# A change to a kernel

A Trainium2 kernel in raw Bass for eight cores. Each change is traced through the code before it is run; then its result is given, and at the end why.

## The inputs

From the reference program:

~~~python
kernel_name = 'mk_prb_d1_jaxref_1024_6a1c0f'
def setup_inputs(seed: int = 0):
    np.random.seed(seed)
    _w = jnp.asarray
    def _L0_attn_setup():
        import math
        import jax, jax.numpy as jnp
        import numpy as np
        H = 16
        def get_alibi_slopes(n):
            def pow2_slopes(n):
                start = 2 ** (-2 ** (-(math.log2(n) - 3)))
                return [start * start ** i for i in range(n)]
            if math.log2(n).is_integer():
                return pow2_slopes(n)
            c = 2 ** math.floor(math.log2(n))
            return pow2_slopes(c) + get_alibi_slopes(2 * c)[0::2][:n - c]
        def alibi_bias(num_heads, L, dtype=jnp.float32):
            slopes = jnp.asarray(get_alibi_slopes(num_heads), dtype=dtype)
            pos = jnp.arange(L)
            rel = (pos[None, :] - pos[:, None]).astype(dtype)
            bias = slopes[:, None, None] * rel[None, :, :]
            causal = pos[None, :] <= pos[:, None]
            return jnp.where(causal[None, :, :], bias, -jnp.inf)
        key = jax.random.key(seed)
        ks = jax.random.split(key, 4)
        D = 1024
        B, L = (2, 2048)
        s_in = 1.0 / math.sqrt(D)
        return {'x': jax.random.normal(ks[0], (B, L, D), dtype=jnp.float32), 'w_in': jax.random.normal(ks[1], (D, 3 * D), dtype=jnp.float32) * s_in, 'b_in': jnp.zeros((3 * D,), dtype=jnp.float32), 'w_out': jax.random.normal(ks[2], (D, D), dtype=jnp.float32) * s_in, 'b_out': jnp.zeros((D,), dtype=jnp.float32)}
    _L0_attn_in = _L0_attn_setup()
    def _L0_ffn_setup():
        import jax, jax.numpy as jnp
        import numpy as np
        HIDDEN = 1024
        INNER = 4096
        def _weight_quant(w):
            scale = 1.0 / jnp.clip(jnp.mean(jnp.abs(w)), 1e-05)
            wq = jnp.clip(jnp.round(w * scale), -1.0, 1.0) / scale
            return w + jax.lax.stop_gradient(wq - w)
        def _act_quant(x):
            scale = 127.0 / jnp.clip(jnp.max(jnp.abs(x), axis=-1, keepdims=True), 1e-05)
            xq = jnp.clip(jnp.round(x * scale), -128.0, 127.0) / scale
            return x + jax.lax.stop_gradient(xq - x)
        def _bitlinear(x, w):
            return jnp.einsum('bsi,oi->bso', _act_quant(x), _weight_quant(w))
        key = jax.random.key(seed)
        k0, k1, k2, k3 = jax.random.split(key, 4)
        x = jax.random.normal(k0, (4, 2048, HIDDEN), dtype=jnp.float32)
        w_gate = jax.random.normal(k1, (INNER, HIDDEN), dtype=jnp.float32) / np.sqrt(HIDDEN)
        w_up = jax.random.normal(k2, (INNER, HIDDEN), dtype=jnp.float32) / np.sqrt(HIDDEN)
        w_down = jax.random.normal(k3, (HIDDEN, INNER), dtype=jnp.float32) / np.sqrt(INNER)
        return {'x': x, 'w_gate': w_gate, 'w_up': w_up, 'w_down': w_down}
    _L0_ffn_in = _L0_ffn_setup()
    _d = {
        "L0_attn_x": _L0_attn_in["x"],
        "L0_attn_w_in": _L0_attn_in["w_in"],
        "L0_attn_b_in": _L0_attn_in["b_in"],
        "L0_attn_w_out": _L0_attn_in["w_out"],
        "L0_attn_b_out": _L0_attn_in["b_out"],
        "L0_ffn_w_gate": _L0_ffn_in["w_gate"],
        "L0_ffn_w_up": _L0_ffn_in["w_up"],
        "L0_ffn_w_down": _L0_ffn_in["w_down"],
    }
    _x0 = _d["L0_attn_x"]
    _d["L0_attn_x"] = jax.random.normal(jax.random.fold_in(jax.random.key(seed), 1), (8, 2048, 1024), dtype=_x0.dtype)
    del _x0
    return _d
~~~

## The kernel

This version passes the check below. Parts that the changes do not touch are left out, as marked.

~~~python
import contextlib
import numpy as np
import ml_dtypes
import concourse.bass as bass
import concourse.mybir as mybir
from concourse.bass_utils import run_bass_kernel_spmd
BFNP = ml_dtypes.bfloat16
F32 = mybir.dt.float32
BF16 = mybir.dt.bfloat16
F8 = mybir.dt.float8e4
AF = mybir.ActivationFunctionType
ALU = mybir.AluOpType
AX = mybir.AxisListType
L, D, H, DH, INNER = 2048, 1024, 16, 64, 4096
NT, ND, NO = L // 128, D // 128, INNER // 128
NB = 6
LAG = 12
MAGIC = float(np.float32(1.5 * 2 ** 23))
EPS = 1e-5
SLOPES = [2.0 ** (-(h + 1) * 0.5) for h in range(H)]
GWH = [128, 256, 256, 512, 512] + [512] * 11
WTH = [127.0 + 45.0 / s for s in SLOPES]
SBANK = {0: (2, 3), 1: (4, 5)}
SEQ = [0, 7, 1, 6, 2, 5, 3, 4]
def head(s, loc):
    return 2 * SEQ[s] + loc
PBANK = (6, 7)
def attn_plan(h, qh):
    gw, W = GWH[h], WTH[h]
    steps = []
    for j in (2 * qh, 2 * qh + 1):
        for ki in range(4 * j + 4):
            k0 = 128 * ki
            exps, mask = [], None
            for qg0 in range(512 * j, 512 * j + 512, gw):
                if qg0 + gw > k0 and qg0 - k0 <= W:
                    exps.append((max(qg0, k0), qg0 + gw, qg0 - k0))
                    if k0 >= qg0:
# ... lines 39 to 47 left out
PLAN = {(h, qh): attn_plan(h, qh) for h in range(H) for qh in range(2)}
EB_COLS = {}
# ... lines 50 to 54 left out
N_EB = len(EB_COLS)
LN_ABS = 16
def chunk_order():
    order = [("abs", 0, r) for r in range(32)]
    for c in range(32):
        order += [("code", 0, c), ("abs", 1, c)]
    order += [("code", 1, c) for c in range(32)]
    order += [("abs", 2, r) for r in range(32)]
    order += [("code", 2, c) for c in range(32)]
    return order
CHUNKS = chunk_order()
CHUNK_N = {chunk: n for n, chunk in enumerate(CHUNKS)}
N_ATTN = CHUNK_N[("abs", 2, 0)]
def attn_units():
    groups = [[("abs", 0, r)] for r in range(LN_ABS, 32)]
    groups += [[("mean", 0)]]
    groups += [[("code", 0, c), ("abs", 1, c)] for c in range(32)]
    groups += [[("mean", 1)]]
    groups += [[("code", 1, c)] for c in range(32)]
    return groups
def attn_order():
# ... lines 76 to 81 left out
    def proj(s):
        nonlocal projs
        order.append(("proj", s, projs // 2, projs % 2))
        projs += 1
    def pv(s, qh, key):
        for loc in range(2):
            if key in PLAN[(head(s, loc), qh)]:
                order.append(("pv", s, qh, loc) + key)
        for loc in range(2):
            st = PLAN[(head(s, loc), qh)].get(key)
            if st is not None and st["last"]:
                if key[0] % 2 == 0:
                    while norm and norm[0][1][1] <= 2 * s + qh - 2:
                        order.append(norm.pop(0)[1])
                order.append(("evac", s, loc, key[0]))
    def spent(s, qh, key):
        us = 0.35
        for loc in range(2):
            st = PLAN[(head(s, loc), qh)].get(key)
            if st is not None:
                us += sum(0.17 + 0.00083 * (q1 - q0) for q0, q1, _ in st["exps"])
        return us
    for s in range(8):
# ... lines 105 to 107 left out
        for qh in range(2):
            keys = keyss[(s, qh)]
            for si, key in enumerate(keys):
# ... lines 111 to 114 left out
                now += spent(s, qh, key)
                while s < 7 and projs < (16 * done) // total:
                    proj(s + 1)
                while norm and norm[0][0] <= now:
                    order.append(norm.pop(0)[1])
                while unit < min(len(units), len(units) * step // (every - 12)):
                    if units[unit][0][0] == "mean" and projs % 2 == 1:
                        proj(s + 1)
                    order.extend(units[unit])
# ... lines 124 to 137 left out
ORDER = attn_order()
# ... lines 139 to 156 left out
AT = step_counts()
def make_consts():
    kl = np.arange(128, dtype=np.float64)
    eb = np.zeros((128, N_EB), dtype=np.float32)
    for (h, delta), c in EB_COLS.items():
        eb[:, c] = (SLOPES[h] * (kl - delta - GWH[h] / 2)).astype(np.float32)
    m01 = (np.arange(128)[:, None] <= np.arange(128)[None, :]).astype(BFNP)
    return eb, m01, np.eye(128).astype(BFNP)
class Sig:
    def __init__(self, sem):
        self.sem = sem
        self.n = 0
    def inc(self, ins, by=1):
        ins.then_inc(self.sem, by)
        self.n += by
    def settled(self, e):
        e.wait_ge(self.sem, self.n)
class Kernel:
# ... lines 175 to 206 left out
    def memory(self):
        nc = self.nc
        ar = nc.alloc_sbuf_tensor("ar", [128, 106144], BF16)
        def b(off, cols, parts=128):
            return ar[0:parts, off:off + cols]
        def f(off, cols, parts=128):
            return ar[0:parts, off:off + 2 * cols].bitcast(F32)
# ... lines 214 to 235 left out
        A = (o + 2560 + 15) // 16 * 16
        X = A + 16384
        V = X + 16384
        WO = V + 16640
        QK = WO + 8192
        WK = QK + 8192
        PB = WK + 4096
        OU = PB + 3072
        RB = OU + 8192
        WB = RB + 4096
        WS = WB + 2048 * NB
# ... lines 247 to 249 left out
        self.junk = b(WS + 4096, 1024)
        self.wv = b(A, 8192)
        self.xt = [f(A + 8192 + 2048 * i, 1024) for i in range(4)]
        self.xn = [f(OU + 2048 * i, 1024) for i in range(2)]
        self.ident = b(PB, 128)
        self.xb = [b(RB + 1024 * i, 1024) for i in range(2)]
        self.nb = [b(RB + 2048 + 1024 * i, 1024) for i in range(2)]
        self.xnfm = b(X, 16384)
        self.afm = [b(A + 2048 * c, 2048) for c in range(ND)]
        self.wo = b(WO, 8192)
        self.v_sb = b(V, NT * 1040)
        self.q_fm = [b(QK + 4096 * i, 2048) for i in range(2)]
        self.k_fm = [b(QK + 2048 + 4096 * i, 2048) for i in range(2)]
        self.wqk = [b(WK + 2048 * i, 2048) for i in range(2)]
        self.p_sb = [[b(PB + 1536 * l + 512 * i, 512) for i in range(3)] for l in range(2)]
        self.o_un = [f(OU + 4096 * l, 2048, 65) for l in range(2)]
        self.rbc = [f(RB + 2048 * l, 1024, 64) for l in range(2)]
        self.oacc = [f(QK + 2048 * i, 1024) for i in range(4)]
        self.mg = b(X, 16384)
        self.mu = b(V, 16384)
        self.md = b(A, 16384)
        self.h2 = [f(WO, 4096), f(QK, 4096)]
        self.n2b = [b(WK + 2048 * i, 2048) for i in range(2)]
        self.nT = [b(PB + 1024 * i, 1024) for i in range(3)]
        self.n2T = [b(OU + 4096 * i, 4096) for i in range(2)]
        self.acc = [f(WB + 2048 * i, 1024) for i in range(2)]
        self.xr = [f(WB + 8192 + 2048 * i, 1024) for i in range(2)]
        self.ys = [f(WB + 4096 + 2048 * i, 1024) for i in range(2)]
        self.P = [nc.alloc_psum_tensor(f"pb{i}", [128, 512], F32) for i in range(8)]
    def signals(self):
        def sems(names):
            return {n: self.stack.enter_context(self.nc.semaphore(n)) for n in names.split()}
        self.d = sems("d_const d_bqk d_bias d_wv d_wo d_wqk0 d_wqk1 d_x0 d_x1 d_x2 d_x3 d_id d_n0 d_n1 "
                      "d_w0 d_w1 d_w2 d_w3 d_w4 d_w5 d_code0 d_code1 d_code2 d_code3 d_sums0 d_sums1 d_rec d_rbc d_mgT d_muT d_mdT "
                      "d_acc0 d_acc1 d_acc2 d_acc3 d_nT0 d_nT1 d_nT2 d_n2s0 d_n2s1 d_n2T0 d_n2T1 "
                      "d_res0 d_res1 d_y0 d_y1")
        self.pe = sems("pe_xT pe_v pe_qk pe_score pe_pv pe_wsum pe_wbc pe_out pe_gate pe_up pe_down")
        self.act = sems("act_sqrt act_xn act_y act_vout act_exp act_abs act_out act_silu")
        self.dve = sems("dve_own dve_xT dve_var dve_rstd dve_amax dve_qs dve_nb dve_qk dve_mask dve_evac dve_recip dve_norm "
                        "dve_wsum dve_wrec dve_wsv dve_code dve_out dve_dq dve_h dve_n2b dve_y")
        self.gp = sems("gp_xb")
    def chunk_read(self, e, n):
        kind, w, i = CHUNKS[n]
        if kind == "abs":
            e.wait_ge(self.act["act_abs"], 32 * w + i + 1)
        else:
            e.wait_ge(self.dve["dve_code"], 32 * w + i + 1)
    def chunk_landed(self, e, n):
        e.wait_ge(self.d["d_w%d" % (n % NB)], 16 * (n // NB + 1))
    def sync(self, e):
        self.loaded = self.stored = 0
        xv = self.x.rearrange("(t p) d -> t p d", p=128)
        e.dma_start(out=self.ident, in_=self.c_id[:]).then_inc(self.d["d_id"], 16)
        for t in range(4):
            e.dma_start(out=self.xt[t], in_=xv[t]).then_inc(self.d["d_x%d" % t], 16)
        e.dma_start(out=self.eb, in_=self.c_eb[:]).then_inc(self.d["d_const"], 16)
        e.dma_start(out=self.m01, in_=self.c_m01[:]).then_inc(self.d["d_const"], 16)
        for t in range(NT):
            if 2 <= t < NT - 2:
                e.wait_ge(self.dve["dve_nb"], t - 1)
                e.dma_start(out=self.xt[(t + 2) % 4], in_=xv[t + 2]).then_inc(self.d["d_x%d" % ((t + 2) % 4)], 16)
            self.sp_loads(e, min(t + 1, LN_ABS))
        self.sp_loads(e, N_ATTN)
        e.wait_ge(self.pe["pe_qk"], 64)
        self.sp_codes_stored(e, 64)
        e.dma_start(out=self.mg.rearrange("p (c t) -> p c t", c=4),
                    in_=self.s_mg.rearrange("t (c p) -> t c p", c=4), transpose=True).then_inc(self.d["d_mgT"], 16)
        self.sp_loads(e, N_ATTN + NB)
        e.wait_ge(self.pe["pe_pv"], self.N_PV)
        e.dma_start(out=self.mu.rearrange("p (c t) -> p c t", c=4),
                    in_=self.s_mu.rearrange("t (c p) -> t c p", c=4), transpose=True).then_inc(self.d["d_muT"], 16)
        e.wait_ge(self.d["d_n0"], 16 * 8)
        e.wait_ge(self.d["d_n1"], 16 * 8)
        for t in range(3):
            self.sp_nT(e, t)
        av = self.s_acc.rearrange("(t p) d -> t p d", p=128)
        for t in range(NT + LAG - 1):
            if t < 3:
                self.sp_loads(e, N_ATTN + 8 * (t + 2))
            elif t < 11:
                self.sp_loads(e, N_ATTN + 32 + 4 * (t - 2))
            if t + 3 < NT:
                self.sp_nT(e, t + 3)
            if t in (5, 7, 9, 11):
                k = (t - 5) // 2
                if k == 0:
                    e.wait_ge(self.pe["pe_out"], 32)
                self.sp_codes_stored(e, 64 + 8 * (k + 1))
                e.dma_start(out=self.md.rearrange("p (c t) -> p c t", c=16)[:, 4 * k:4 * k + 4, :],
                            in_=self.s_md[:, 512 * k:512 * k + 512].rearrange("t (c p) -> t c p", c=4),
                            transpose=True).then_inc(self.d["d_mdT"], 16)
            s = t - LAG + 1
            if s >= 0:
                par = s % 2
                e.wait_ge(self.d["d_n2s0"], 16 * (s + 1))
                e.wait_ge(self.d["d_n2s1"], 16 * (s + 1))
                if s >= 2:
                    e.wait_ge(self.pe["pe_down"], 2 * (s - 1))
                e.dma_start(out=self.n2T[par].rearrange("p (c t) -> p c t", c=NO),
                            in_=self.s_n2[128 * s:128 * s + 128, :].rearrange("t (c p) -> t c p", c=NO),
                            transpose=True).then_inc(self.d["d_n2T%d" % par], 16)
                if s < 2:
                    e.wait_ge(self.dve["dve_code"], 96)
                    for i in range(4):
                        e.wait_ge(self.d["d_acc%d" % i], 16 * 4)
                else:
                    e.wait_ge(self.dve["dve_y"], 2 * (s - 1))
                e.dma_start(out=self.acc[par], in_=av[s]).then_inc(self.d["d_res%d" % par], 16)
                e.dma_start(out=self.xr[par], in_=xv[s]).then_inc(self.d["d_res%d" % par], 16)
    def sp_loads(self, e, upto):
        for n in range(self.loaded, upto):
            if n >= NB:
                self.chunk_read(e, n - NB)
                kind, w, c = CHUNKS[n - NB]
                if kind == "code":
                    self.sp_codes(e, 32 * w + c + 1)
            _, w, c = CHUNKS[n]
            src = self.wsrc[w][c] if w < 2 else self.wsrc[w][c // 8, c % 8]
            e.dma_start(out=self.wqb[n % NB], in_=src).then_inc(self.d["d_w%d" % (n % NB)], 16)
        self.loaded = upto
    def sp_codes(self, e, upto):
        for done in range(self.stored, upto):
            w, c = divmod(done, 32)
            e.wait_ge(self.dve["dve_code"], done + 1)
            e.dma_start(out=self.wdst[w][c] if w < 2 else self.wdst[w][c // 8, c % 8],
                        in_=self.wqm[done % 4]).then_inc(self.d["d_code%d" % (done % 4)], 16)
        self.stored = max(self.stored, upto)
    def sp_codes_stored(self, e, n):
        self.sp_codes(e, n)
        for i in range(4):
            e.wait_ge(self.d["d_code%d" % i], 4 * n)
    def sp_nT(self, e, t):
        if t >= 3:
            e.wait_ge(self.pe["pe_up"], 8 * (t - 2))
        e.dma_start(out=self.nT[t % 3].rearrange("p (c t) -> p c t", c=ND),
                    in_=self.s_n[128 * t:128 * t + 128, :].rearrange("t (c p) -> t c p", c=ND),
                    transpose=True).then_inc(self.d["d_nT%d" % (t % 3)], 16)
    def tensor(self, e):
        e.wait_ge(self.d["d_id"], 16)
        e.wait_ge(self.dve["dve_own"], 1)
        self.pe_xT(e, 0)
        e.wait_ge(self.d["d_bias"], 32)
        for t in range(NT):
            if t + 1 < NT:
                self.pe_xT(e, t + 1)
            e.wait_ge(self.dve["dve_xT"], t + 1)
            for half in range(2):
                k = 2 * t + half
                if t == 0:
                    e.wait_ge(self.d["d_wv"], 16 * (half + 1))
                if k >= 4:
                    e.wait_ge(self.act["act_vout"], k - 3)
                for c in range(ND):
                    e.matmul(self.P[k % 4][:], self.xnfm[:, 2048 * c + 128 * t:2048 * c + 128 * t + 128],
                             self.wv[:, 1024 * c + 512 * half:1024 * c + 512 * half + 512],
                             start=(c == 0), stop=False)
                e.matmul(self.P[k % 4][:], self.ones_row, self.bv_row[0:1, 512 * half:512 * half + 512],
                         start=False, stop=True).then_inc(self.pe["pe_v"], 1)
            if t % 4 == 3:
                for half in range(4):
                    self.pe_proj(e, 0, t // 2 - 1 + half // 2, half % 2)
        e.wait_ge(self.act["act_vout"], 2 * NT)
        e.wait_ge(self.d["d_const"], 32)
        for ev in ORDER:
            if ev[0] == "proj":
                self.pe_proj(e, *ev[1:])
            elif ev[0] == "score":
                self.pe_score(e, ev[1:])
            elif ev[0] == "pv":
                self.pe_pv(e, ev[1:])
            elif ev[0] == "mean":
                self.pe_mean(e, ev[1])
        e.wait_ge(self.d["d_wo"], 16)
        e.wait_ge(self.act["act_exp"], self.N_EXP)
        for t in range(NT):
            if t % 8 == 0:
                e.wait_ge(self.dve["dve_norm"], 30 if t == 0 else 32)
            for half in range(2):
                k = 2 * t + half
                if t >= 2:
                    e.wait_ge((self.act["act_out"], self.dve["dve_out"])[half], t - 1)
                for c in range(ND):
                    e.matmul(self.P[2 + k % 4][:], self.afm[c][:, 128 * t:128 * t + 128],
                             self.wo[:, 1024 * c + 512 * half:1024 * c + 512 * half + 512],
                             start=(c == 0), stop=False)
                e.matmul(self.P[2 + k % 4][:], self.ones_row, self.bo_row[0:1, 512 * half:512 * half + 512],
                         start=False, stop=True).then_inc(self.pe["pe_out"], 1)
        mg = self.mg.bitcast(F8).rearrange("p (c t o) -> p c o t", c=4, o=2)
        mu = self.mu.bitcast(F8).rearrange("p (c t o) -> p c o t", c=4, o=2)
        md = self.md.bitcast(F8).rearrange("p (c t o) -> p c o t", c=16, o=2)
        for t in range(NT + LAG):
            if t < NT:
                e.wait_ge(self.d["d_nT%d" % (t % 3)], 16 * (t // 3 + 1))
                for codes, sem, landed in ((mg, "pe_gate", "d_mgT"), (mu, "pe_up", "d_muT")):
                    if t == 0:
                        e.wait_ge(self.d[landed], 16)
                    for oc in range(8):
                        g = 16 * t + oc + (0 if sem == "pe_gate" else 8)
                        self.pe_ring(e, g)
                        for c in range(ND):
                            ins = e.matmul(self.P[g % 6][:], self.nT[t % 3][:, 128 * c:128 * c + 128],
                                           codes[:, c // 2, c % 2, 512 * oc:512 * oc + 512],
                                           start=(c == 0), stop=(c == ND - 1))
                        ins.then_inc(self.pe[sem], 1)
                        if t == 4 and sem == "pe_gate" and oc == 0:
                            self.pe_sum(e, 2)
                        if t == 4 and sem == "pe_gate" and oc == 6:
                            self.pe_bcast(e, 2)
            s = t - LAG
            if s >= 0:
                if s == 0:
                    e.wait_ge(self.d["d_mdT"], 64)
                    e.wait_ge(self.dve["dve_wsv"], 3)
                e.wait_ge(self.d["d_n2T%d" % (s % 2)], 16 * (s // 2 + 1))
                for half in range(2):
                    if s >= 1:
                        e.wait_ge(self.dve["dve_y"], 2 * s - 1 + half)
                    for c in range(NO):
                        ins = e.matmul(self.P[6 + half][:], self.n2T[s % 2][:, 128 * c:128 * c + 128],
                                       md[:, c // 2, c % 2, 512 * half:512 * half + 512],
                                       start=(c == 0), stop=(c == NO - 1))
                    ins.then_inc(self.pe["pe_down"], 1)
    def pe_xT(self, e, t):
        e.wait_ge(self.gp["gp_xb"], t + 1)
        if t >= 2:
            e.wait_ge(self.dve["dve_xT"], t - 1)
        bank = self.P[4 + t % 2][:].bitcast(BF16)
        for c in range(ND):
            ins = e.transpose(bank[:, 128 * c:128 * c + 128], self.xb[t % 2][:, 128 * c:128 * c + 128], self.ident)
        ins.then_inc(self.pe["pe_xT"], 1)
    def pe_ring(self, e, g):
        if g < 6:
            e.wait_ge(self.act["act_out"], NT)
            e.wait_ge(self.dve["dve_out"], NT)
            return
        t, i = divmod(g - 6, 16)
        if i < 8:
            e.wait_ge(self.act["act_silu"], 8 * t + i + 1)
        else:
            e.wait_ge(self.dve["dve_h"], 8 * t + i - 7)
    def pe_sum(self, e, w):
        e.wait_ge(self.dve["dve_wsum"], w + 1)
        e.matmul(self.P[7][0:1, 0:1], self.accs[:, 32:33], self.ones_col, start=True, stop=True).then_inc(self.pe["pe_wsum"], 1)
    def pe_bcast(self, e, w):
        e.wait_ge(self.dve["dve_wrec"], w + 1)
        e.matmul(self.P[7][0:128, 2:4], self.ones_row128[0:1, :], self.accs[0:1, 33:35],
                 start=True, stop=True).then_inc(self.pe["pe_wbc"], 1)
    def pe_mean(self, e, w):
        e.wait_ge(self.dve["dve_qk"], self.qk_before[w])
        self.pe_sum(e, w)
        self.pe_bcast(e, w)
    def pe_proj(self, e, hp, k, half):
        g = 8 * hp + k
        tc, qk = divmod(k, 2)
        if half == 0:
            if k == 0:
                e.wait_ge(self.d["d_wqk%d" % (hp % 2)], 32 * (hp // 2 + 1))
            if g >= 2:
                e.wait_ge(self.dve["dve_qk"], g - 1)
            if qk == 1 and self.wbc_before.get((hp, k), 0):
                e.wait_ge(self.dve["dve_wsv"], self.wbc_before[(hp, k)])
        for c in range(4 * half, 4 * half + 4):
            ins = e.matmul(self.P[PBANK[qk]][:], self.wqk[hp % 2][:, 1024 * qk + 128 * c:1024 * qk + 128 * c + 128],
                           self.xnfm[:, 2048 * c + 512 * tc:2048 * c + 512 * tc + 512],
                           start=(c == 0), stop=(c == ND - 1))
        if half == 1:
            ins.then_inc(self.pe["pe_qk"], 1)
    def pe_score(self, e, key):
        hp, qh, loc, j, ki = key
        st = PLAN[(head(hp, loc), qh)][(j, ki)]
        at = AT[key]
        if j == 0 and ki == 0:
            e.wait_ge(self.dve["dve_qk"], 8 * hp + 8)
        if self.exp_of_bank[key]:
            e.wait_ge(self.act["act_exp"], self.exp_of_bank[key])
        a, z = st["wlo"], st["whi"]
        e.matmul(self.P[at["bank"]][0:128, 0:z - a],
                 self.k_fm[hp % 2][64 * loc:64 * loc + 64, 128 * ki:128 * ki + 128],
                 self.q_fm[hp % 2][64 * loc:64 * loc + 64, a:z],
                 start=True, stop=True, tile_position=(64 * loc, 0)).then_inc(self.pe["pe_score"], 1)
    def pe_pv(self, e, key):
        hp, qh, loc, j, ki = key
        st = PLAN[(head(hp, loc), qh)][(j, ki)]
        at = AT[key]
        e.wait_ge(self.act["act_exp"], at["exp"])
        if at["mask"]:
            e.wait_ge(self.dve["dve_mask"], at["mask"])
        if st["first"] and self.evac_of_bank[key]:
            e.wait_ge(self.dve["dve_evac"], self.evac_of_bank[key])
        h = head(hp, loc)
        a, z = st["wlo"] - 512 * j, st["whi"] - 512 * j
        e.matmul(self.P[loc][0:65, a:z], self.v_sb[:, 1040 * ki + 65 * h:1040 * ki + 65 * h + 65],
                 self.p_sb[loc][at["ring"]][:, a:z], start=st["first"], stop=st["last"],
                 skip_group_check=True).then_inc(self.pe["pe_pv"], 1)
    def scalar(self, e):
        e.wait_ge(self.dve["dve_own"], 1)
        for i in range(NT + 3):
            if i < NT:
                e.wait_ge(self.dve["dve_var"], i + 1)
                e.activation(out=self.rstd[:, i:i + 1], in_=self.var[:, i:i + 1], func=AF.Sqrt).then_inc(self.act["act_sqrt"], 1)
            if 1 <= i <= NT:
                t = i - 1
                e.wait_ge(self.dve["dve_qs"], t + 1)
                e.wait_ge(self.act["act_xn"], t + 1)
                e.activation(out=self.xt[t % 4], in_=self.xn[t % 2], func=AF.Identity,
                             scale=self.qs[:, t:t + 1], bias=self.magic).then_inc(self.act["act_y"], 1)
            if i >= 3:
                t = i - 3
                for half in range(2):
                    k = 2 * t + half
                    o = 1040 * t + 520 * half
                    e.wait_ge(self.pe["pe_v"], k + 1)
                    e.copy(out=self.v_sb[:, o:o + 520].rearrange("p (h d) -> p h d", d=65)[:, :, 0:64],
                           in_=self.P[k % 4][:].rearrange("p (h d) -> p h d", d=64)).then_inc(self.act["act_vout"], 1)
            if i < NT:
                e.wait_ge(self.dve["dve_rstd"], i + 1)
                if i >= 2:
                    e.wait_ge(self.dve["dve_amax"], i - 1)
                    e.wait_ge(self.gp["gp_xb"], i - 1)
                    e.wait_ge(self.act["act_y"], i - 1)
                e.activation(out=self.xn[i % 2], in_=self.xt[i % 4], func=AF.Identity,
                             scale=self.rstd[:, i:i + 1], bias=self.shift[:, i:i + 1]).then_inc(self.act["act_xn"], 1)
            if 1 <= i <= LN_ABS:
                self.act_abs(e, 0, i - 1)
        for ev in ORDER:
            if ev[0] == "score":
                self.act_exp(e, ev[1:])
            elif ev[0] == "abs":
                self.act_abs(e, ev[1], ev[2])
        e.wait_ge(self.pe["pe_score"], self.N_EXP)
        av = self.s_acc.rearrange("(t p) d -> t p d", p=128)
        for t in range(NT + 1):
            if t < NT:
                if t >= 4:
                    e.wait_ge(self.d["d_acc%d" % (t % 4)], 16 * (t // 4))
                e.wait_ge(self.pe["pe_out"], 2 * t + 1)
                e.copy(out=self.oacc[t % 4][:, 0:512], in_=self.P[2 + 2 * (t % 2)][:]).then_inc(self.act["act_out"], 1)
            if t > 0:
                e.wait_ge(self.act["act_out"], t)
                e.wait_ge(self.dve["dve_out"], t)
                e.dma_start(out=av[t - 1], in_=self.oacc[(t - 1) % 4]).then_inc(self.d["d_acc%d" % ((t - 1) % 4)], 16)
        e.wait_ge(self.dve["dve_dq"], 1)
        for t in range(NT):
            if t == 1:
                for i in range(4):
                    e.wait_ge(self.d["d_acc%d" % i], 16 * 4)
            if t >= 2:
                e.wait_ge(self.dve["dve_n2b"], 2 * (t - 1))
            for oc in range(8):
                e.wait_ge(self.pe["pe_gate"], 8 * t + oc + 1)
                e.activation(out=self.h2[t % 2][:, 512 * oc:512 * oc + 512], in_=self.P[(16 * t + oc) % 6][:], func=AF.Silu,
                             scale=self.dqg[:, t:t + 1]).then_inc(self.act["act_silu"], 1)
                if t < 4:
                    self.act_abs(e, 2, 8 * t + oc)
    def act_abs(self, e, w, r):
        n = CHUNK_N[("abs", w, r)]
        self.chunk_landed(e, n)
        if r == 0 and w > 0:
            e.wait_ge(self.dve["dve_wsum"], w)
        if w + r > 0:
            e.wait_ge(self.act["act_abs"], 32 * w + r)
        e.activation(out=self.junk, in_=self.wqb[n % NB], func=AF.Abs,
                     accum_out=self.accs[:, r:r + 1]).then_inc(self.act["act_abs"], 1)
    def act_exp(self, e, key):
        hp, qh, loc, j, ki = key
        st = PLAN[(head(hp, loc), qh)][(j, ki)]
        at = AT[key]
        h = head(hp, loc)
        e.wait_ge(self.pe["pe_score"], at["score"])
        if self.pv_of_buffer[key]:
            e.wait_ge(self.pe["pe_pv"], self.pv_of_buffer[key])
        for q0, q1, delta in st["exps"]:
            col = EB_COLS[(h, delta)]
            ins = e.activation(out=self.p_sb[loc][at["ring"]][:, q0 - 512 * j:q1 - 512 * j],
                               in_=self.P[at["bank"]][0:128, q0 - st["wlo"]:q1 - st["wlo"]],
                               func=AF.Exp, bias=self.eb[:, col:col + 1])
        ins.then_inc(self.act["act_exp"], 1)
    def vector(self, e):
        own = self.own = Sig(self.dve["dve_own"])
        e.memset(self.magic, MAGIC)
        e.memset(self.qscale, 0.125)
        e.memset(self.ones_col, 1.0)
        e.memset(self.ones_row128, 1.0)
        e.memset(self.v_sb.rearrange("p (h d) -> p h d", d=65)[:, :, 64:65], 1.0)
        own.inc(e.memset(self.ones_row, 1.0))
        for i in range(NT + 2):
            if i < NT:
                self.dve_stats(e, i)
            if 1 <= i <= NT:
                self.dve_amax(e, i - 1)
            if i < NT:
                self.dve_rstd(e, i)
            if 1 <= i <= NT:
                t = i - 1
                e.wait_ge(self.pe["pe_xT"], t + 1)
                e.tensor_copy(out=self.xnfm.rearrange("p (c t) -> p c t", c=ND)[:, :, 128 * t:128 * t + 128],
                              in_=self.P[4 + t % 2][:].bitcast(BF16).rearrange("p (c t) -> p c t", c=ND)).then_inc(self.dve["dve_xT"], 1)
            if i >= 2:
                t = i - 2
                e.wait_ge(self.act["act_y"], t + 1)
                if t >= 2:
                    e.wait_ge(self.d["d_n%d" % (t % 2)], 16 * (t // 2))
                e.tensor_scalar(out=self.nb[t % 2].rearrange("t (c o p) -> t c o p", c=4, o=2),
                                in0=self.xt[t % 4].rearrange("t (c p o) -> t c o p", c=4, o=2), scalar1=MAGIC, scalar2=None,
                                op0=ALU.subtract).then_inc(self.dve["dve_nb"], 1)
            if i == 5:
                e.wait_ge(self.d["d_bqk"], 32)
                own.inc(e.tensor_scalar_mul(out=self.b_qk[:, 0:8], in0=self.b_qk[:, 0:8], scalar1=0.125))
                own.settled(e)
            if i >= 6 and i % 4 == 2:
                self.dve_qk(e, 0, i // 2 - 3)
                self.dve_qk(e, 0, i // 2 - 2)
        self.dve_qk(e, 0, 6)
        self.dve_qk(e, 0, 7)
        for ev in ORDER:
            if ev[0] == "score":
                self.dve_mask(e, ev[1:])
            elif ev[0] == "proj":
                if ev[3] == 1:
                    self.dve_qk(e, ev[1], ev[2])
            elif ev[0] == "evac":
                _, hp, loc, j = ev
                e.wait_ge(self.pe["pe_pv"], self.pv_of_evac[ev])
                i = 2 * hp + j // 2
                if i >= 2:
                    e.wait_ge(self.dve["dve_norm"], 2 * (i - 1))
                e.tensor_copy(out=self.o_un[loc][:, 512 * j:512 * j + 512],
                              in_=self.P[loc][0:65, :]).then_inc(self.dve["dve_evac"], 1)
            elif ev[0] == "nrec":
                self.dve_nrec(e, ev[1])
            elif ev[0] == "nmul":
                self.dve_nmul(e, ev[1], ev[2])
            elif ev[0] == "mean":
                self.dve_sum(e, ev[1])
                self.dve_mean(e, ev[1])
            elif ev[0] == "code":
                self.dve_code(e, ev[1], ev[2])
        for t in range(NT):
            if t >= 4:
                e.wait_ge(self.d["d_acc%d" % (t % 4)], 16 * (t // 4))
            e.wait_ge(self.pe["pe_out"], 2 * t + 2)
            e.tensor_copy(out=self.oacc[t % 4][:, 512:1024], in_=self.P[3 + 2 * (t % 2)][:]).then_inc(self.dve["dve_out"], 1)
            if t == 1:
                self.dve_nrec(e, 15)
            if t in (5, 6):
                self.dve_nmul(e, 15, t - 5)
        own.inc(e.tensor_scalar(out=self.dqg, in0=self.dq1, scalar1=self.mav[0], scalar2=None, op0=ALU.mult))
        own.inc(e.tensor_scalar(out=self.dqu, in0=self.dq1, scalar1=self.mav[1], scalar2=None, op0=ALU.mult))
        own.settled(e)
        e.memset(self.st, 0.0).then_inc(self.dve["dve_dq"], 1)
        for t in range(NT + LAG):
            if t < NT:
                self.dve_up(e, t)
                if t == 3:
                    self.dve_sum(e, 2)
                self.dve_quant(e, t)
                if t == 3:
                    self.dve_mean(e, 2)
            if t >= LAG:
                self.dve_y(e, t - LAG)
    def dve_nrec(self, e, i):
        e.wait_ge(self.d["d_sums%d" % (i % 2)], 32 * (i // 2 + 1))
        e.reciprocal(out=self.sums[i % 2], in_=self.sums[i % 2]).then_inc(self.dve["dve_recip"], 1)
    def dve_nmul(self, e, i, loc):
        c0 = 1024 * (i % 2)
        e.wait_ge(self.d["d_rbc"], 32 * (i + 1))
        e.wait_ge(self.dve["dve_evac"], 4 * (i + 1))
        e.tensor_tensor(out=self.afm[SEQ[i // 2]][64 * loc:64 * loc + 64, c0:c0 + 1024], in0=self.o_un[loc][0:64, c0:c0 + 1024],
                        in1=self.rbc[loc], op=ALU.mult).then_inc(self.dve["dve_norm"], 1)
    def dve_stats(self, e, t):
        own = self.own
        e.wait_ge(self.d["d_x%d" % (t % 4)], 16 * (t // 4 + 1))
        for i in range(2):
            own.inc(e.bn_stats(out=self.bst[:, 6 * i:6 * i + 6], in_=self.xt[t % 4][:, 512 * i:512 * i + 512]))
        own.settled(e)
        own.inc(e.bn_aggr(out=self.mv, in_=self.bst))
        own.settled(e)
        e.tensor_scalar(out=self.var[:, t:t + 1], in0=self.mv[:, 1:2], scalar1=EPS, scalar2=None,
                        op0=ALU.add).then_inc(self.dve["dve_var"], 1)
    def dve_rstd(self, e, t):
        own, a, v = self.own, self.ln, self.var[:, t:t + 1]
        rs = self.rstd[:, t:t + 1]
        e.wait_ge(self.act["act_sqrt"], t + 1)
        own.inc(e.reciprocal(out=rs, in_=rs))
        own.settled(e)
        own.inc(e.scalar_tensor_tensor(out=a, in0=rs, scalar=v, in1=rs, op0=ALU.mult, op1=ALU.mult))
        own.settled(e)
        own.inc(e.tensor_scalar(out=a, in0=a, scalar1=-0.5, scalar2=1.5, op0=ALU.mult, op1=ALU.add))
        own.settled(e)
        own.inc(e.tensor_tensor(out=rs, in0=rs, in1=a, op=ALU.mult))
        own.settled(e)
        e.scalar_tensor_tensor(out=self.shift[:, t:t + 1], in0=self.mv[:, 0:1], scalar=-1.0, in1=rs,
                               op0=ALU.mult, op1=ALU.mult).then_inc(self.dve["dve_rstd"], 1)
    def dve_amax(self, e, t):
        own = self.own
        amax, qs = self.amax[:, t:t + 1], self.qs[:, t:t + 1]
        e.wait_ge(self.act["act_xn"], t + 1)
        e.reduce_max(out=amax, in_=self.xn[t % 2], axis=AX.X, apply_absolute_value=True).then_inc(self.dve["dve_amax"], 1)
        e.wait_ge(self.dve["dve_amax"], t + 1)
        own.inc(e.tensor_scalar_max(out=amax, in0=amax, scalar1=1e-5))
        own.settled(e)
        own.inc(e.tensor_scalar_mul(out=self.dq1[:, t:t + 1], in0=amax, scalar1=1.0 / 127.0))
        own.inc(e.reciprocal(out=qs, in_=amax))
        own.settled(e)
        e.tensor_scalar_mul(out=qs, in0=qs, scalar1=127.0).then_inc(self.dve["dve_qs"], 1)
    def dve_up(self, e, t):
        hs = self.h2[t % 2]
        for oc in range(8):
            e.wait_ge(self.pe["pe_up"], 8 * t + oc + 1)
            e.wait_ge(self.act["act_silu"], 8 * t + oc + 1)
            e.scalar_tensor_tensor(out=hs[:, 512 * oc:512 * oc + 512], in0=self.P[(16 * t + 8 + oc) % 6][:],
                                   scalar=self.dqu[:, t:t + 1], in1=hs[:, 512 * oc:512 * oc + 512],
                                   op0=ALU.mult, op1=ALU.mult).then_inc(self.dve["dve_h"], 1)
            if 4 <= t < 12 and oc % 2 == 1:
                self.dve_code(e, 2, 4 * (t - 4) + oc // 2)
    def dve_quant(self, e, t):
        own, hs = self.own, self.h2[t % 2]
        s = self.st[:, 2 + t % 2:3 + t % 2]
        e.wait_ge(self.dve["dve_h"], 8 * t + 8)
        own.inc(e.reduce_max(out=s, in_=hs, axis=AX.X, apply_absolute_value=True))
        own.settled(e)
        own.inc(e.tensor_scalar_max(out=s, in0=s, scalar1=1e-5))
        own.settled(e)
        own.inc(e.tensor_scalar_mul(out=self.dq2[:, t:t + 1], in0=s, scalar1=1.0 / 127.0))
        own.inc(e.reciprocal(out=s, in_=s))
        own.settled(e)
        own.inc(e.tensor_scalar_mul(out=s, in0=s, scalar1=127.0))
        own.settled(e)
        own.inc(e.tensor_scalar(out=hs, in0=hs, scalar1=s, scalar2=MAGIC, op0=ALU.mult, op1=ALU.add))
        own.settled(e)
        for hf in range(2):
            if t >= 1:
                e.wait_ge(self.d["d_n2s%d" % hf], 16 * t)
            e.tensor_scalar(out=self.n2b[hf].rearrange("t (c o p) -> t c o p", c=8, o=2),
                            in0=hs[:, 2048 * hf:2048 * hf + 2048].rearrange("t (c p o) -> t c o p", c=8, o=2),
                            scalar1=MAGIC, scalar2=None, op0=ALU.subtract).then_inc(self.dve["dve_n2b"], 1)
    def dve_y(self, e, s):
        own, par = self.own, s % 2
        own.inc(e.tensor_scalar(out=self.ddq[:, s:s + 1], in0=self.dq2[:, s:s + 1], scalar1=self.mav[2], scalar2=None, op0=ALU.mult))
        own.settled(e)
        e.wait_ge(self.d["d_res%d" % par], 32 * (s // 2 + 1))
        own.inc(e.tensor_tensor(out=self.acc[par], in0=self.acc[par], in1=self.xr[par], op=ALU.add))
        own.settled(e)
        if s >= 2:
            e.wait_ge(self.d["d_y%d" % par], 16 * (s // 2))
        for half in range(2):
            e.wait_ge(self.pe["pe_down"], 2 * s + half + 1)
            e.scalar_tensor_tensor(out=self.ys[par][:, 512 * half:512 * half + 512], in0=self.P[6 + half][:],
                                   scalar=self.ddq[:, s:s + 1], in1=self.acc[par][:, 512 * half:512 * half + 512],
                                   op0=ALU.mult, op1=ALU.add).then_inc(self.dve["dve_y"], 1)
    def dve_sum(self, e, w):
        a = self.accs
        e.wait_ge(self.act["act_abs"], 32 * (w + 1))
        e.reduce_sum(out=a[:, 32:33], in_=a[:, 0:32], axis=AX.X).then_inc(self.dve["dve_wsum"], 1)
    def dve_mean(self, e, w):
        own, a = self.own, self.accs
        e.wait_ge(self.pe["pe_wsum"], w + 1)
        own.inc(e.tensor_scalar_mul(out=a[0:1, 33:34], in0=self.P[7][0:1, 0:1], scalar1=1.0 / (4096.0 * 1024)))
        own.settled(e)
        own.inc(e.tensor_scalar_max(out=a[0:1, 33:34], in0=a[0:1, 33:34], scalar1=1e-5))
        own.settled(e)
        e.reciprocal(out=a[0:1, 34:35], in_=a[0:1, 33:34]).then_inc(self.dve["dve_wrec"], 1)
        e.wait_ge(self.pe["pe_wbc"], w + 1)
        e.tensor_copy(out=self.mav[w], in_=self.P[7][0:128, 2:3])
        e.tensor_copy(out=self.wsv[w], in_=self.P[7][0:128, 3:4]).then_inc(self.dve["dve_wsv"], 1)
        e.wait_ge(self.dve["dve_wsv"], w + 1)
    def dve_code(self, e, w, c):
        own, n, done = self.own, CHUNK_N[("code", w, c)], 32 * w + c
        self.chunk_landed(e, n)
        if done:
            e.wait_ge(self.dve["dve_code"], done)
        own.inc(e.tensor_scalar(out=self.wqs[0], in0=self.wqb[n % NB], scalar1=self.wsv[w], scalar2=0.5, op0=ALU.mult, op1=ALU.is_gt))
        own.inc(e.tensor_scalar(out=self.wqs[1], in0=self.wqb[n % NB], scalar1=self.wsv[w], scalar2=-0.5, op0=ALU.mult, op1=ALU.is_lt))
        own.settled(e)
        if done >= 4:
            e.wait_ge(self.d["d_code%d" % (done % 4)], 16 * (done // 4))
        e.tensor_tensor(out=self.wqm[done % 4].bitcast(F8), in0=self.wqs[0], in1=self.wqs[1],
                        op=ALU.subtract, saturate=False).then_inc(self.dve["dve_code"], 1)
    def dve_mask(self, e, key):
        hp, qh, loc, j, ki = key
        st = PLAN[(head(hp, loc), qh)][(j, ki)]
        at = AT[key]
        if not at["mask"]:
            return
        pbuf = self.p_sb[loc][at["ring"]]
        e.wait_ge(self.act["act_exp"], at["exp"])
        m = st["mask"] - 512 * j
        e.tensor_tensor(out=pbuf[:, m:m + 128], in0=pbuf[:, m:m + 128], in1=self.m01,
                        op=ALU.mult).then_inc(self.dve["dve_mask"], 1)
    def dve_qk(self, e, hp, k):
        tc, qk = divmod(k, 2)
        par = hp % 2
        e.wait_ge(self.pe["pe_qk"], 8 * hp + k + 1)
        bank, bias = self.P[PBANK[qk]], self.b_qk[:, 8 * qk + SEQ[hp]:8 * qk + SEQ[hp] + 1]
        if qk == 0:
            e.tensor_scalar(out=self.q_fm[par][:, 512 * tc:512 * tc + 512], in0=bank[:], scalar1=self.qscale,
                            scalar2=bias, op0=ALU.mult, op1=ALU.add).then_inc(self.dve["dve_qk"], 1)
        else:
            e.tensor_scalar(out=self.k_fm[par][:, 512 * tc:512 * tc + 512], in0=bank[:], scalar1=bias,
                            scalar2=None, op0=ALU.add).then_inc(self.dve["dve_qk"], 1)
    def gpsimd(self, e):
        for half in range(2):
# ... lines 852 to 860 left out
        for i in range(NT + 2):
            if i < NT:
                e.wait_ge(self.act["act_xn"], i + 1)
                if i >= 2:
                    e.wait_ge(self.pe["pe_xT"], i - 1)
                e.tensor_copy(out=self.xb[i % 2], in_=self.xn[i % 2]).then_inc(self.gp["gp_xb"], 1)
            if i >= 2:
# ... lines 868 to 902 left out
    def gp_nrec(self, e, i):
        e.wait_ge(self.dve["dve_recip"], i + 1)
        e.dma_start(out=self.s_rec[i].rearrange("l (p f) -> p l f", f=8),
                    in_=self.sums[i % 2].rearrange("p (l f) -> p l f", l=2)).then_inc(self.d["d_rec"], 16)
    def gp_nbc(self, e, i):
        e.wait_ge(self.d["d_rec"], 16 * (i + 1))
        if i > 0:
            e.wait_ge(self.dve["dve_norm"], 2 * i)
        for loc in range(2):
            e.dma_start(out=self.rbc[loc],
                        in_=self.s_rec[i, loc][None, :].broadcast_to([64, 1024])).then_inc(self.d["d_rbc"], 16)
    def gp_wqk(self, e, s):
        if s >= 2:
            e.wait_ge(self.pe["pe_qk"], 8 * (s - 1))
        for qk in range(2):
            c0 = D * qk + 128 * SEQ[s]
            e.dma_start(out=self.wqk[s % 2][:, 1024 * qk:1024 * qk + 1024].rearrange("p (c f) -> p c f", f=128),
                        in_=self.w_in[:, c0:c0 + 128].rearrange("(c p) f -> p c f", p=128)).then_inc(self.d["d_wqk%d" % (s % 2)], 16)
# ... lines 921 to 950 left out
    def build(self):
        self.counts()
        with self.stack:
            with self.nc.Block() as block:
                block.sync(self.sync)
                block.tensor(self.tensor)
                block.vector(self.vector)
                block.scalar(self.scalar)
                block.gpsimd(self.gpsimd)
        return self.nc
BUILT = {}
def program():
    if "nc" not in BUILT:
        BUILT["nc"] = Kernel().build()
    return BUILT["nc"]
# ... lines 966 to 981 left out
~~~

## The check

Each version is built for the chip and then run in the instruction-level simulator with its race detector on. The run must end, and the outputs must be finite and agree with the reference within bounds. A version can fail by a data race, a semaphore race, a deadlock, NaN or inf, wrong values, a read of memory that it has not written, or a refusal by the build. The simulator fills memory that was never written with NaN and refuses most reads of bytes that still belong to an earlier tile.

## Change 1, to the kernel above

~~~diff
--- before.py
+++ after.py
@@ -387,11 +387,12 @@
     def tensor(self, e):
         e.wait_ge(self.d["d_id"], 16)
         e.wait_ge(self.dve["dve_own"], 1)
-        self.pe_xT(e, 0)
+        for t in range(3):
+            self.pe_xT(e, t)
         e.wait_ge(self.d["d_bias"], 32)
         for t in range(NT):
-            if t + 1 < NT:
-                self.pe_xT(e, t + 1)
+            if t + 3 < NT:
+                self.pe_xT(e, t + 3)
             e.wait_ge(self.dve["dve_xT"], t + 1)
             for half in range(2):
                 k = 2 * t + half
~~~

### Trace

1. The hunk is single, in `tensor`.
 - `self.pe_xT(e, 0)` becomes a loop over t = 0, 1, 2. It touches `xb[t % 2]`, banks 4 and 5, and semaphores gp_xb, dve_xT and pe_xT.
 - Inside `for t in range(NT)`, `pe_xT(e, t + 1)` guarded by `t + 1 < NT` becomes `pe_xT(e, t + 3)` guarded by `t + 3 < NT`. The matmuls of trip t stay after it.

2. Trip count: the prologue issues t = 0, 1, 2 and the loop issues 3..15 on trips 0..12. That makes 16 transposes groups, each once, in ascending order. The pe_xT count is therefore still t + 1 after group t, and the consumers' thresholds (`pe_xT >= t + 1` in `vector`, `pe_xT >= i - 1` in `gpsimd`) keep their meaning.

3. Can a transpose overwrite a bank that VectorE has not yet drained? `pe_xT(t)` holds `if t >= 2: e.wait_ge(self.dve["dve_xT"], t - 1)`. Group 2 writes bank 4 and waits dve_xT >= 1, the copy of group 0 from bank 4. Group 3 writes bank 5 and waits dve_xT >= 2, the copy of group 1. Group 15 waits 14, the copy of group 13 from bank 5. The V products use `P[k % 4]`, banks 0 to 3, and `pe_proj` uses banks 6 and 7. No bank conflict arises from the move.

4. Is `xb` reused too early? gpsimd writes `xb[i % 2]` only after `pe_xT >= i - 1` for i >= 2, so group i - 2 has been read. The deeper lookahead does not weaken that wait.

5. Does the prologue finish? Group 0 needs gp_xb >= 1, hence act_xn >= 1, from ScalarE trip i = 0. Group 1 needs act_xn >= 2 from trip 1. Group 2 needs gp_xb >= 3 and dve_xT >= 1.
 - gpsimd i = 2 waits `act_xn >= 3` and `pe_xT >= 1`; the latter is met by group 0.
 - ScalarE trip 2 issues act_xn number 3 after `dve_rstd >= 3`, `dve_amax >= 1`, `gp_xb >= 1` and `act_y >= 1`. The block `if i >= 3` is not entered at i = 2, so no pe_v wait stands in front.
 - VectorE trip 1 copies group 0 on pe_xT >= 1, giving dve_xT = 1.
 Groups 0 to 2 therefore complete, with pe_xT = 3.

6. PE trip t = 0, first statement: `pe_xT(e, 3)`. It waits `gp_xb >= 4` before anything else. Who supplies the fourth increment? gpsimd trip i = 3: `e.wait_ge(self.act["act_xn"], i + 1)`, that is act_xn >= 4, then the `tensor_copy` with `.then_inc(self.gp["gp_xb"], 1)`.

7. Who supplies act_xn = 4? ScalarE trip i = 3, whose statements run in this order: sqrt for tile 3; act_y for t = 2; then `if i >= 3:` with t = 0, which waits `e.wait_ge(self.pe["pe_v"], k + 1)` for k = 0 (pe_v >= 1) and k = 1 (pe_v >= 2); and only after those the `activation(out=self.xn[i % 2], ...)` that increments act_xn to 4. Before this point act_xn is 3, one per trip i = 0, 1, 2.

8. Who supplies pe_v = 1? Only `.then_inc(self.pe["pe_v"], 1)` on the bias matmul of PE trip t = 0, half 0, which lies after `pe_xT(e, 3)` in the same in-order stream. The wait in step 6 blocks the sequence ahead of that matmul. The cycle is: PE waits gp_xb 4, gpsimd waits act_xn 4, ScalarE waits pe_v 1, PE holds pe_v 1 behind its wait.

9. Does some reordering escape it? The Trainium skill says TensorE matmuls start and complete in program order, with only weight loads pulled ahead, and ScalarE's queue is strict FIFO. Neither lets the trip-0 matmul pass the waiting transpose, or the act_xn activation pass the `v_sb` copy. Cross-check with the previous lookahead: trip 0 asked for group 1, needing act_xn 2, which comes at i = 1 with no pe_v wait; in general group t + 1 needs act_xn t + 2 from trip i = t + 1, which awaits V tile t - 2 only. With t + 3, trip i = t + 3 awaits V tile t itself, which is not yet issued.

10. Lines of `gpsimd` are left out, but the printed loop shows the gp_xb increment behind act_xn. VectorE meanwhile stops as well, at trip 4 for act_sqrt 5, which sits behind the same ScalarE wait.

11. Banks and buffers remain protected, so no race precedes the stall. The cycle of steps 6 to 8 depends on no timing and is met on PE's first loop trip, before any V product. The forecast is a deadlock.

Verdict before the run: it deadlocks (chance of passing: 2 in 100).

### Result

The version deadlocked.

~~~text
DeadlockException: Deadlock detected!
simulate(): machine quiescent with 5 timeline(s) still parked — deadlock:
  Core 0: ACT waits for PE, PE waits for PL, PL waits for ACT.
  Core 0: ACT is stuck at I-11037 (EventSemaphore, just before kernel.py:563): pe_v (Sem147) is 0 and must be >= 1. PE I-878 (Matmult, kernel.py:407) would add 1, but comes 20 instructions after I-858, where PE is stuck; 31 more instructions would add to it.
  Core 0: PE is stuck at I-858 (EventSemaphore, just before kernel.py:479): gp_xb (Sem186) is 3 and must be >= 4. PL I-13422 (TensorCopy, kernel.py:867) would add 1, but comes 2 instructions after I-13420, where PL is stuck; 12 more instructions would add to it.
  Core 0: PL is stuck at I-13420 (EventSemaphore, just before kernel.py:867): act_xn (Sem158) is 3 and must be >= 4. ACT I-11045 (Activation, kernel.py:571) would add 1, but comes 8 instructions after I-11037, where ACT is stuck; 12 more instructions would add to it.
  Core 0: SP is stuck at I-61 (EventSemaphore, just before kernel.py:310): dve_nb (Sem171) is 2 and must be >= 3. DVE I-8142 (TensorScalarPtr, kernel.py:653) would add 1, but comes 23 instructions after I-8119, where DVE is stuck; 13 more instructions would add to it.
  Core 0: DVE is stuck at I-8119 (EventSemaphore, just before kernel.py:748): act_xn (Sem158) is 3 and must be >= 4. ACT I-11045 (Activation, kernel.py:571) would add 1, but comes 8 instructions after I-11037, where ACT is stuck; 12 more instructions would add to it.
~~~

## Trying a fix

Steps 6 to 8 found this cycle: pe_v 0 against 1, gp_xb 3 against 4, act_xn 3 against 4. A repair must put group t + 3 behind V tile t. Lookahead two does, since act_xn t + 3 awaits only tile t - 1, and keeps deeper prefetch.

~~~diff
--- before.py
+++ after.py
@@ -388,10 +388,10 @@
         e.wait_ge(self.d["d_id"], 16)
         e.wait_ge(self.dve["dve_own"], 1)
-        for t in range(3):
+        for t in range(2):
             self.pe_xT(e, t)
         e.wait_ge(self.d["d_bias"], 32)
         for t in range(NT):
-            if t + 3 < NT:
-                self.pe_xT(e, t + 3)
+            if t + 2 < NT:
+                self.pe_xT(e, t + 2)
             e.wait_ge(self.dve["dve_xT"], t + 1)
             for half in range(2):
~~~

Trip t now asks for gp_xb t + 3, whose ScalarE trip t + 2 waits for pe_v 2t, reached in PE trip t - 1. Two prologue groups plus 14 in the loop make 16. The dve_xT waits still guard both banks, and the pe_qk waits of VectorE trips 6, 10 and 14 are met by PE trips 3, 7 and 11. The remaining risk is a wait in the left-out gpsimd lines, which seems small. Chance of passing: 93 in 100.

The patched version passed the check.

The run confirms that the cycle is gone and that no wait in the left-out `gpsimd` lines blocks lookahead two; the patched version was not run on a chip. The patch cures the fault and gives up the third group of lookahead. "A repair must put group t + 3 behind V tile t" is too strong: starting ScalarE's V copy later than `if i >= 3:`, with its dependents, is another place to mend.

## Why change 1 failed

The code decides: an in-order stream may not wait for a count whose supply chain needs an increment that the same stream issues later. ScalarE's `if i >= 3:` block, placed ahead of the `xn` activation, bounds the lookahead at two groups; the kernel before the change used one and so had a trip to spare. A chip would hang too, since the cycle is in the programmed waits and the Trainium skill's TensorE page lets only weight loads move ahead. The chip outcome is not run.

The trace in hindsight. Steps 6 to 8 decided it, and the message prints their three waits.

Step 10 is false in "at trip 4 for act_sqrt 5". VectorE's trip 4 calls `dve_amax(e, 3)` before `dve_rstd(e, 4)`, and it is parked there on act_xn >= 4 (I-8119). The act_sqrt >= 5 wait comes later in that trip and is not reached.

The first result settles that the prologue and the d_bias wait complete, which step 5 traced only for the prologue.

To carry over. When a lookahead in one engine's loop is deepened, follow each wait that now comes earlier through each supplying engine's program order, and check that no statement ahead of the needed increment, in that trip or an earlier one, waits for work that the first engine issues only after its own wait.
